# A change to a kernel

A Trainium2 kernel in raw Bass. Each change is traced through the code before it is run; then its result is given, and at the end why.

## The inputs

From the reference program:

~~~python
kernel_name = 'mk_adaln_d2_jaxref_r4_6a6db6'
~~~

The reference program's inputs, by name, type and shape:

~~~text
L0_attn_x: float32 [4, 1024, 256]
L0_attn_Wk: float32 [4, 128, 256]
L0_attn_Wq: float32 [4, 128, 256]
L0_attn_Wv: float32 [4, 128, 256]
L0_attn_W_out: float32 [256, 512]
L0_attn_b_out: float32 [256]
L0_ffn_weight: float32 [256, 256]
L0_ffn_bias: float32 [256]
L0_c: float32 [4, 256]
L0_wmod: float32 [256, 1536]
L1_attn_in_proj_w: float32 [256, 1024]
L1_attn_conv_w: float32 [512, 1, 4]
L1_attn_conv_b: float32 [512]
L1_attn_x_proj_w: float32 [512, 33]
L1_attn_dt_proj_w: float32 [1, 512]
L1_attn_dt_proj_b: float32 [512]
L1_attn_A_log: float32 [512, 16]
L1_attn_D_param: float32 [512]
L1_attn_c_proj_w: float32 [512, 256]
L1_ffn_wf: float32 [256, 256]
L1_ffn_uf: float32 [256, 256]
L1_ffn_bf: float32 [256]
L1_ffn_wi: float32 [256, 256]
L1_ffn_ui: float32 [256, 256]
L1_ffn_bi: float32 [256]
L1_ffn_wc: float32 [256, 256]
L1_ffn_uc: float32 [256, 256]
L1_ffn_bc: float32 [256]
L1_ffn_wo: float32 [256, 256]
L1_ffn_uo: float32 [256, 256]
L1_ffn_bo: float32 [256]
L1_ffn_in_c: float32 [256]
L1_c: float32 [4, 256]
L1_wmod: float32 [256, 1536]
~~~

## The kernel

This version passes the check below. Parts that the changes do not touch are left out, as marked.

~~~python
from contextlib import ExitStack, contextmanager
import concourse.bass as bass
from concourse import mybir
F32 = mybir.dt.float32
BF16 = mybir.dt.bfloat16
I32 = mybir.dt.int32
ALU = mybir.AluOpType
ACT = mybir.ActivationFunctionType
AX = mybir.AxisListType
P = 128
B, T, E = 4, 1024, 256
KE = E // P
J = T // P
HEADS = 4
DILATION = [1, 2, 4, 8]
DV = 128
NORM = DV ** -0.5
DI, NS = 512, 16
KD = DI // P
TAPS = 4
BLOCK = 32
HALF = 512
EPS = 1e-5
NEG = -1e30
ROWVECS = [(0, 2), (0, 3), (0, 4), (0, 5), (1, 2), (1, 5)]
GA0, SB0, CB0, GB0, GA1, GB1 = range(6)
COLVECS = [(0, 0, 1), (1, 0, 1), (1, 3, 4)]
PER_BATCH = {'pe': 222, 'act': 194, 'dve': 334, 'pool': 75, 'rows': 1, 'load': 2, 'rowload': 1, 'store': 1, 'xstore': 1}
PER_SCAN = {"pe": 8, "act": 6, "dve": 8, "pool": 4}
class Mark:
    def __init__(self, line, const, batch, scan):
        self.line, self.const, self.batch, self.scan = line, const, batch, scan
    def before(self, n):
        return Mark(self.line, self.const - n, self.batch, self.scan)
class Line:
    def __init__(self, clock, name, sem, step=1):
        self.clock, self.name, self.sem, self.step = clock, name, sem, step
        self.count = 0
        clock.lines.append(self)
    def tick(self, ins):
        ins.then_inc(self.sem, self.step)
        self.count += 1
        return self.now()
    def now(self):
        return Mark(self, self.count, self.clock.batch, self.clock.scan)
class Clock:
    def __init__(self, nc):
        self.nc, self.lines, self.batch, self.scan = nc, [], None, None
        self.idle, self.seen = {}, {}
    def value(self, mark):
# ... lines 51 to 55 left out
        return v * mark.line.step
    def wait(self, eng, *marks, alone=False):
        waited = False
        for m in marks:
            if m is None:
                continue
            key = (eng.engine, m.line.name, m.batch is not None, m.scan is not None)
            if self.seen.get(key, -1) >= m.const:
                continue
            self.seen[key] = m.const
            eng.wait_ge(m.line.sem, self.value(m))
            waited = True
            if eng is self.nc.sync:
                eng.sem_inc(self.idle[eng.engine], 1)
        if alone and waited and eng is not self.nc.sync:
            eng.sem_inc(self.idle[eng.engine], 1)
    def enter(self, kind, reg):
        if kind == "batch":
            self.batch = reg
        else:
            self.scan = reg
    @contextmanager
    def loop(self, kind, n):
        start = {line: line.count for line in self.lines}
        per = PER_BATCH if kind == "batch" else PER_SCAN
        self.seen = {}
        with self.nc.Fori(0, n) as i:
            self.enter(kind, i)
            yield i
            got = {line.name: line.count - start[line] for line in self.lines if line.count > start[line]}
            assert got == per, (kind, got)
            for line in start:
                line.count = start[line] + n * got.get(line.name, 0)
            self.enter(kind, None)
        self.seen = {}
def build(nc, d):
    with ExitStack() as ctx:
        def sb(name, shape, dt=F32):
            return ctx.enter_context(nc.sbuf_tensor(name, shape, dt))
        def semaphore(name):
            return ctx.enter_context(nc.semaphore(name))
        clock = Clock(nc)
        wait, ds = clock.wait, bass.ds
        pe, act, dve, pool, sp = nc.tensor, nc.scalar, nc.vector, nc.gpsimd, nc.sync
        PE, AC, DV_, PO = (Line(clock, n, semaphore("done_" + n)) for n in ("pe", "act", "dve", "pool"))
        for eng, n in ((pe, "pe"), (act, "act"), (dve, "dve"), (pool, "pool"), (sp, "sp")):
            clock.idle[eng.engine] = semaphore("idle_" + n)
        def dma_line(name):
            return Line(clock, name, semaphore("dma_" + name), 16)
        ps = ctx.enter_context(nc.psum_tensor("ps", [P, 8, HALF], F32))
        def load(name, shape, src, line, queue=sp, dt=F32):
            t = sb(name, shape, dt)
            return t, line.tick(queue.dma_start(t[:], src))
        w0, w1 = dma_line("w0"), dma_line("w1")
        wqT = sb("wqT", [P, HEADS, KE, DV])
        wkT = sb("wkT", [P, HEADS, KE, DV])
        wvT = sb("wvT", [P, HEADS, KE, DV])
        woT = sb("woT", [P, HEADS, E])
        ffnT = sb("ffnT", [P, KE, E])
        inw = sb("inw", [P, KE, 2 * DI])
        xpw = sb("xpw", [P, KD, 2 * NS])
        dtcol = sb("dtcol", [P, KD, P])
        cpw = sb("cpw", [P, KD, E])
        GATES = ["f", "i", "c", "o"]
        gw = {g: sb("gw" + g, [P, KE, E]) for g in GATES}
        gu = {g: sb("gu" + g, [P, KE, E]) for g in GATES}
        vecs = sb("vecs", [P, 64])
        VEC = {"conv": 0, "convb": 16, "dtb": 20, "D": 24, "bf": 28, "bi": 30, "bc": 32, "c0": 34, "dtw": 36, "dtx": 40}
        negA = sb("negA", [P, KD, NS])
        bias_rows = sb("bias_rows", [P, 3, E])
        identF = sb("identF", [P, P])
        identB = sb("identB", [P, P], BF16)
        maskf = sb("maskf", [P, P])
        masks = sb("masks", [P, HEADS, P], BF16)
        pick = sb("pick", [96, 2 * NS + 1, P], BF16)
        neghalf = sb("neghalf", [P, J])
        modT = sb("modT", [P, 12, B])
        modTb = [sb(f"modTb{l}", [P, n]) for l, n in enumerate((4, 8))]
# ... lines 134 to 136 left out
        xres = sb("xres", [P, J, E])
        cT = sb("cT", [P, KE, T])
# ... lines 139 to 145 left out
        arena = sb("arena", [P, 29200])
        used = [0]
        def carve(n):
            o = used[0]
            used[0] += n
            assert used[0] <= arena.shape[1], used[0]
            return arena[:, o:o + n]
        def rows_view(a):
            return a.rearrange("p (j e) -> p j e", e=E)
        hA_flat = carve(KE * T)
        hA = hA_flat.rearrange("p (k t) -> p k t", k=KE)
        xb_flat = carve(KD * (T + TAPS - 1) + 4)
# ... lines 158 to 160 left out
        sz_flat = carve(J * DI)
# ... lines 162 to 168 left out
        R = [ring[:, 2 * i * T:2 * (i + 1) * T] for i in range(5)]
        y2 = [a.rearrange("p (g d) -> p g d", g=J) for a in (xb_flat[:, 0:2 * T], R[0])]
        y2T = dt
        hnA, tmpA, pxA = rows_view(R[0]), rows_view(R[1]), rows_view(xb_flat[:, 0:2 * T])
        gates = {"f": xc[:, 0:2, :], "i": xc[:, 2:4, :],
                 "c": xb_flat[:, 2 * T:4 * T].rearrange("p (k t) -> p k t", k=KE)}
        hnB, hB, tmpB = rows_view(R[2]), R[3].rearrange("p (k t) -> p k t", k=KE), rows_view(R[4])
        qT, kT = R[4][:, 0:T], R[4][:, T:2 * T]
        xin, xrow = rows_view(hA_flat), rows_view(sz_flat[:, 2 * T:4 * T])
# ... lines 178 to 181 left out
        mod_d = nc.dram_tensor("mod_scratch", (B, 6, E), F32).ap()
        px_d = nc.dram_tensor("px_scratch", (B, T, E), F32).ap()
        xr_d = nc.dram_tensor("xr_scratch", (B, T, E), F32).ap()
        m = {}
        wm = arena[:, 0:2 * KE * 6 * E].rearrange("p (l k c) -> p l k c", l=2, k=KE)
        cTin = sb("cTin", [P, 2, KE, B])
        w0.tick(sp.dma_start(cTin[:], d["cT"]))
        w0.tick(sp.dma_start(wm, d["wmod"]))
        wn = arena[:, 8192:8192 + 2 * E].rearrange("p (j e) -> p j e", e=E)
        w0.tick(sp.dma_start(wn, d["ffn_w"]))
        w0.tick(sp.dma_start(vecs[:, 0:44], d["vecs"]))
        w0.tick(sp.dma_start(negA[:], d["A_log"]))
        m["first"] = w0.now()
        for t, n in ((wqT, "wqT"), (wkT, "wkT"), (wvT, "wvT"), (woT, "woT")):
            w1.tick(act.dma_start(t[:], d[n]))
        w1.tick(act.dma_start(bias_rows[:], d["bias_rows"].rearrange("(o a) e -> o a e", o=1).broadcast_to([P, 3, E])))
        w1.tick(act.dma_start(inw[:], d["inw"]))
        w1.tick(act.dma_start(xpw[:], d["xpw"]))
        w1.tick(act.dma_start(cpw[:], d["cpw"]))
        for g in GATES:
            w1.tick(act.dma_start(gw[g][:], d["w" + g]))
            w1.tick(act.dma_start(gu[g][:], d["u" + g]))
        m["weights"] = w1.now()
        z = PO.tick(pool.memset(identF[:], 0.0))
        z2 = PO.tick(pool.memset(pick[:], 0.0))
        PO.tick(pool.memset(neghalf[:], -0.5))
        wait(pool, z)
        idm = PO.tick(pool.affine_select(out=identF[:], in_=identF[:], compare_op=ALU.not_equal, fill=1.0, base=0,
                                         pattern=[[-1, P]], channel_multiplier=1))
        wait(pool, z2)
        for part in range(3):
            zp = PO.tick(pool.affine_select(out=pick[:, 0:2 * NS, :], in_=pick[:, 0:2 * NS, :], compare_op=ALU.not_equal, fill=1.0,
                                            base=-32 * part, pattern=[[-1, 2 * NS], [0, P]], channel_multiplier=1))
            wait(pool, zp)
        cp = None
        for h, dil in enumerate(DILATION):
            L = J // dil
            wait(pool, cp)
            k = PO.tick(pool.memset(maskf[:], 0.0))
            mk = maskf[:].rearrange("p (b l) -> p b l", l=L)
            for pattern, base, mult in (([[-L, P // L], [-1, L]], 0, 1), ([[L, P // L], [0, L]], L - 1, -1),
                                        ([[-L, P // L], [0, L]], 0, 1)):
                wait(pool, k)
                k = PO.tick(pool.affine_select(out=mk, in_=mk, compare_op=ALU.is_ge, fill=NEG, base=base,
                                               pattern=pattern, channel_multiplier=mult))
            wait(dve, k)
            cp = DV_.tick(dve.tensor_copy(masks[:, h, :], maskf[:]))
        wait(dve, idm)
        DV_.tick(dve.tensor_copy(identB[:], identF[:]))
        m["consts"] = (DV_.now(), PO.now())
        wait(act, m["first"])
        sc_ = AC.tick(act.activation(cTin[:], cTin[:], ACT.Silu))
        wait(pe, m["first"], sc_)
        modr = arena[0:B, 20000:20000 + 6 * E].rearrange("b (v e) -> b v e", e=E)
        pr = {}
        for n, (l, v) in enumerate(ROWVECS):
            for k in range(KE):
                x = pe.matmul(ps[0:B, n // 2, (n % 2) * E:(n % 2 + 1) * E], cTin[:, l, k, :],
                              wm[:, l, k, v * E:(v + 1) * E], start=(k == 0), stop=(k == KE - 1))
        pr = PE.tick(x)
        for v, (l, s, c) in enumerate(COLVECS):
            for w, idx in enumerate((s, c)):
                for kk in range(KE):
# ... lines 245 to 247 left out
                                      wm[:, l, k, idx * E + kk * P:idx * E + (kk + 1) * P], cTin[:, l, k, :],
                                      start=(k == 0), stop=(k == KE - 1))
        pc = PE.tick(x)
        wait(dve, pr)
        r = DV_.tick(dve.tensor_copy(modr, ps[0:B, 0:3, :].rearrange("b n (v e) -> b (n v) e", e=E)))
        msgn = arena[0:B, 22000:22000 + 6 * E].rearrange("b (v e) -> b v e", e=E)
        wait(dve, r)
        s = DV_.tick(dve.tensor_scalar(msgn, modr, 0.0, 2.0, ALU.is_ge, ALU.mult))
        wait(dve, s)
        s = DV_.tick(dve.tensor_scalar(msgn, msgn, -1.0, None, ALU.add))
        wait(dve, s)
        s = DV_.tick(dve.tensor_scalar(modr[:, CB0, :], modr[:, CB0, :], 1.0, None, ALU.add))
        for v in (GA0, GB0, GA1, GB1):
            s = DV_.tick(dve.tensor_tensor(modr[:, v, :], modr[:, v, :], msgn[:, v, :], ALU.mult))
        wait(dve, s)
        for v in (GA0, GB0, GA1, GB1):
            s = DV_.tick(dve.scalar_tensor_tensor(modr[:, v, :], modr[:, v, :], 0.25, msgn[:, v, :], ALU.max, ALU.mult))
        wait(sp, s)
        md = st = dma_line("store")
        md.tick(sp.dma_start(mod_d, modr))
        wait(dve, pc)
        s = DV_.tick(dve.tensor_copy(modT[:].rearrange("p c b -> p (c b)"), ps[:, 3, 0:12 * B]))
        wait(dve, s)
        for v in range(3):
            s = DV_.tick(dve.tensor_scalar(modT[:, v * 4 + 2:v * 4 + 4, :], modT[:, v * 4 + 2:v * 4 + 4, :], 1.0, None, ALU.add))
        ea = AC.tick(act.activation(negA[:], negA[:], ACT.Exp))
        wait(dve, ea)
        DV_.tick(dve.tensor_scalar(negA[:], negA[:], -1.0, None, ALU.mult))
        wait(dve, m["first"])
        for k in range(KE):
            DV_.tick(dve.tensor_copy(cT[:, k, :], vecs[:, VEC["c0"] + k:VEC["c0"] + k + 1].broadcast_to([P, T])))
        for k in range(KD):
            DV_.tick(dve.tensor_copy(dtcol[:, k, :], vecs[:, VEC["dtx"] + k:VEC["dtx"] + k + 1].broadcast_to([P, P])))
        def quantise(src, out, nblk, scr, after, result):
            wait(dve, *after)
            a = DV_.tick(dve.tensor_reduce(amax[:, 0:nblk], src, AX.X, ALU.max, apply_absolute_value=True))
            wait(dve, a)
            a = DV_.tick(dve.tensor_scalar(qsc[:, 0:nblk], amax[:, 0:nblk], 1.0 / 7.5, 1e-30, ALU.mult, ALU.max))
            wait(dve, a)
            a = DV_.tick(dve.reciprocal(qinv[:, 0:nblk], qsc[:, 0:nblk]))
            yield 1.5
            sc_b = qsc[:, 0:nblk].unsqueeze(2).broadcast_to([P, nblk, BLOCK])
            inv_b = qinv[:, 0:nblk].unsqueeze(2).broadcast_to([P, nblk, BLOCK])
            wait(dve, a)
            a = DV_.tick(dve.tensor_tensor(src, src, inv_b, ALU.mult))
            yield 1.5
            wait(dve, a)
            a = DV_.tick(dve.tensor_scalar(scr.bitcast(I32), src.bitcast(I32), 0x7F800000, None, ALU.bitwise_and))
            wait(dve, a)
            a = DV_.tick(dve.tensor_scalar(scr, scr, 1.0, 1.5 * 2 ** 20, ALU.max, ALU.mult))
            yield 1.5
            wait(dve, a)
            a = DV_.tick(dve.tensor_tensor(out, src, scr, ALU.add))
            yield 1.5
            wait(dve, a)
            a = DV_.tick(dve.tensor_tensor(out, out, scr, ALU.subtract))
            yield 1.5
            wait(dve, a)
            result["done"] = DV_.tick(dve.tensor_tensor(out, out, sc_b, ALU.mult))
        def row_stats(chain, src, after):
            stats, mv, veps, rstd = norm[chain]
            wait(dve, *after)
            for j in range(J):
                a = DV_.tick(dve.bn_stats(stats[:, j, :], src[:, j, :]))
            wait(dve, a, alone=True)
            for j in range(J):
                a = DV_.tick(dve.bn_aggr(mv[:, j, :], stats[:, j, :]))
            wait(dve, a)
            a = DV_.tick(dve.tensor_scalar(veps[:], mv[:, :, 1], EPS, None, ALU.add))
            wait(pool, a, alone=True)
            return PO.tick(pool.tensor_tensor(rstd[:], veps[:], neghalf[:], ALU.pow))
        def ln_columns(chain, src, hn, dst, banks, layer, col, after, done):
            r = row_stats(chain, src, after)
            _, mv, _, rstd = norm[chain]
            yield 2.5
            wait(dve, r)
            marks = []
            for j in range(J):
                marks.append(DV_.tick(dve.tensor_scalar(hn[:, j, :], src[:, j, :], mv[:, j, 0:1], rstd[:, j:j + 1],
                                                        ALU.subtract, ALU.mult)))
            yield 1.5
            freed = [None] * len(banks)
            n = 0
            for jh in range(2):
                wait(pe, marks[4 * jh + 3], *after)
                for k in range(KE):
                    q = banks[n % len(banks)]
                    wait(pe, freed[n % len(banks)])
                    for jj in range(4):
                        x = pe.transpose(ps[:, q, jj * P:(jj + 1) * P], hn[:, jh * 4 + jj, k * P:(k + 1) * P], identF[:])
                    x = PE.tick(x)
                    wait(act, x)
                    out = dst[:, k, :].rearrange("e (p j) -> e j p", j=J)[:, jh * 4:(jh + 1) * 4, :]
                    mod_ = modTb[layer]
                    a = AC.tick(act.activation(out, ps[:, q, :].rearrange("e (j p) -> e j p", j=4), ACT.Identity,
                                               bias=mod_[:, col + k:col + k + 1], scale=mod_[:, col + 2 + k:col + 3 + k]))
                    freed[n % len(banks)] = a
                    n += 1
                    yield
            done["ln" + chain] = a
        def add_branch(gate, res, tmp, q, bank, mark, after):
            wait(dve, mark, *after)
            two = slice(2 * q, 2 * q + 2)
            a = DV_.tick(dve.tensor_tensor(tmp[:, two, :], ps[:, bank, :].rearrange("p (j e) -> p j e", j=2),
                                           gate.broadcast_to([P, 2, E]), ALU.mult))
            wait(dve, a)
            return a, DV_.tick(dve.tensor_tensor(res[:, two, :], res[:, two, :], tmp[:, two, :], ALU.add))
        def bias_to_residual(gate, which, res, after):
            wait(pool, *after, alone=True)
            a = PO.tick(pool.tensor_tensor(gbias[:], rowmod[:, gate, :], bias_rows[:, which, :], ALU.mult))
            wait(pool, a, alone=True)
            return PO.tick(pool.tensor_tensor(res, res, gbias[:].unsqueeze(1).broadcast_to([P, J, E]), ALU.add))
        def everything():
            return PE.now(), AC.now(), DV_.now(), PO.now()
        wqd = arena[:, 9000:9000 + 2 * E]
        wscr = arena[:, 10000:10000 + 2 * E]
        v32 = lambda a: a.rearrange("p (n b) -> p n b", b=BLOCK)
        qd = {}
        for _ in quantise(v32(arena[:, 8192:8192 + 2 * E]), v32(wqd), 2 * E // BLOCK, v32(wscr), (m["first"],), qd):
            pass
        wait(pe, qd["done"])
        for k in range(KE):
            for jo in range(2):
                x = pe.transpose(ps[:, 4, (k * 2 + jo) * P:(k * 2 + jo + 1) * P],
                                 wqd[:, jo * E + k * P:jo * E + (k + 1) * P], identF[:])
        x = PE.tick(x)
        wait(dve, x)
        DV_.tick(dve.tensor_copy(ffnT[:].rearrange("p k e -> p (k e)"), ps[:, 4, :]))
        for eng in (pe, act, dve, pool, sp):
            wait(eng, m["weights"], md.now(), PE.now(), AC.now(), DV_.now(), PO.now())
        lx, ld, lr, sx = dma_line("rows"), dma_line("load"), dma_line("rowload"), dma_line("xstore")
        done = {}
        def load_rows(b, free):
            wait(sp, *free)
            lx.tick(sp.dma_start(xin, d["x"][ds(b, 1), :, :].rearrange("o (j p) e -> p (o j) e", p=P)))
        def chain_b(b, xfree):
            one = ds(b, 1)
            xloaded = lx.now()
            wait(sp, *xfree)
            ld.tick(sp.dma_start(xrow, d["x"][one, :, :].rearrange("o (p j) e -> p (o j) e", j=J)))
            ld.tick(sp.dma_start(rowmod[:], mod_d[one, 0:4, :].broadcast_to([P, 4, E])))
            loaded = ld.now()
            wait(dve, *xfree, alone=True)
            mt = DV_.tick(dve.tensor_copy(modTb[0][:], modT[:, 0:4, one].rearrange("p c o -> p (c o)")))
            wait(act, mt)
            yield
            yield from ln_columns("B", xin, hnB, hB, (0, 1, 2, 3), 0, 0, (xloaded, *xfree), done)
            bias0 = bias_to_residual(GA0, 0, xrow, (loaded,))
            q_ev = k_ev = e_ev = v_ev = att_ev = None
            wait(pe, done["lnB"])
            bankpair = lambda q, n: (ps[:, q, 0:n] if n <= HALF else ps[:, q:q + 2, :].rearrange("p a c -> p (a c)"))
            for h, dil in enumerate(DILATION):
                L = J // dil
# ... lines 401 to 456 left out
            for q in range(4):
                for j in (2 * q, 2 * q + 1):
                    hs = [h for h in range(HEADS) if j % DILATION[h] == 0]
                    for h in hs:
                        L = J // DILATION[h]
# ... lines 462 to 486 left out
            xd = rows_view(xd_flat)
            wait(pe, q_["done"])
            for k in range(KE):
                for jh in range(2):
# ... lines 491 to 494 left out
                    wait(act, x)
                    xt = AC.tick(act.activation(hB[:, k, jh * HALF:(jh + 1) * HALF], ps[:, bank, :], ACT.Copy))
                    yield
            wait(pe, xt)
            for q in range(4):
                for j in (2 * q, 2 * q + 1):
                    for k in range(KE):
# ... lines 502 to 506 left out
            one = ds(b, 1)
            wait(sp, done.get("resA"))
            lr.tick(sp.dma_start(rowmod1[:], mod_d[one, 4:5, :].broadcast_to([P, 1, E])))
            wait(dve, done.get("lnA"), alone=True)
            mt = DV_.tick(dve.tensor_copy(modTb[1][:], modT[:, 4:12, one].rearrange("p c o -> p (c o)")))
            wait(act, mt)
            yield from ln_columns("B", xrow, hnB, hB, (0, 1, 2, 3), 1, 0, (res,), done)
            wait(act, res, done.get("storedA"), done.get("lnA"))
            AC.tick(act.activation(xres[:], xrow, ACT.Copy))
        def mamba(b):
            first = everything()
            wait(dve, *first, st.now())
            pad = DV_.tick(dve.memset(xb_pad[:, :, 0:TAPS - 1], 0.0))
            wait(pe, *first)
            wait(act, *first, st.now())
            ev = [None] * 8
            for kd in range(KD):
                for c in range(2):
                    i = kd * 2 + c
                    bank = 4 + i % 4
                    wait(pe, ev[i - 4] if i >= 4 else None)
                    for k in range(KE):
                        x = pe.matmul(ps[:, bank, :], inw[:, k, kd * P:(kd + 1) * P], hB[:, k, c * HALF:(c + 1) * HALF],
# ... lines 530 to 547 left out
            def z_rows(g):
                bank = g % 4
                wait(pe, zev[g - 4] if g >= 4 else None)
                for k in range(KE):
                    x = pe.matmul(ps[:, bank, :], hB[:, k, g * P:(g + 1) * P], inw[:, k, DI:2 * DI],
# ... lines 553 to 610 left out
            def dt_and_u(kd):
                wait(dve, ln[kd // 2], rl, xcd)
                a = DV_.tick(dve.tensor_tensor(dt[:, kd, :], dt[:, kd, :], tb[:, kd, :], ALU.add))
                wait(dve, a)
                return a, DV_.tick(dve.tensor_tensor(u[:, kd, :], dt[:, kd, :], xc[:, kd, :], ALU.mult))
# ... lines 616 to 637 left out
            for pair in range(KD // 2):
# ... lines 639 to 682 left out
                def scan_pass(it, final):
# ... lines 684 to 687 left out
                    def scan(q, s, row, last, gone):
                        h = hbuf[row[1]][:, q, :]
                        wait(act, last, alone=True)
                        decay = AC.tick(act.activation(abuf[:, q, :], dt[:, tiles[q], :], ACT.Exp, scale=cols_(tiles[q], s)))
                        wait(pool, row[0], gone, alone=True)
                        inp = PO.tick(pool.tensor_tensor(h, u[:, tiles[q], :], bsb[:, row[1], :], ALU.mult))
                        wait(dve, decay, inp)
                        return inp, DV_.tick(dve.tensor_tensor_scan(h, abuf[:, q, :], h, 0.0, ALU.mult, ALU.add))
                    def product(q, parity, states, y):
                        wait(dve, states, row_c, y)
                        return DV_.tick(dve.tensor_tensor(gbuf[:, q, :], hbuf[parity][:, q, :], cps, ALU.mult))
                    for half in range(2):
# ... lines 700 to 705 left out
                        if not final:
                            wait(pe, copy_b, alone=True)
                            row_b = PE.tick(broadcast_row(6, s_ + 2))
                        in1, scan1 = scan(1, s_, (here, half), scan1, gone1)
# ... lines 710 to 716 left out
                        prod1 = product(1, half, scan1, y1)
                        wait(pe, prod1, alone=True)
                        if more:
                            row_c = PE.tick(broadcast_row(4, s_ + NS + 1))
# ... lines 721 to 726 left out
        def chain_a(b):
            wait(pe, *everything())
            wait(act, *everything())
            wait(dve, *everything())
            n = 0
            freed = [None, None]
# ... lines 733 to 744 left out
            wait(pe, yt)
            wait(dve, lr.now())
            for q in range(4):
                bank = 6 + q % 2
# ... lines 749 to 755 left out
                x = PE.tick(x)
                freed[q % 2], res = add_branch(rowmod1[:], xres, tmpA, q, bank, x, (yt,))
                yield
            wait(sp, res)
            done["resA"] = res
            done["storedA"] = sx.tick(sp.dma_start(xr_d[ds(b, 1), :, :].rearrange("o (p j) e -> p (o j) e", j=J), xres[:]))
            wait(pe, *freed)
            yield from ln_columns("A", xres, hnA, hA, (6, 7), 1, 4, (res,), done)
            wait(pe, done["lnA"])
            ev = []
            n = 0
            for g in "fic":
                for mt_ in range(KE):
                    for c in range(2):
                        bank = 6 + n % 2
                        wait(pe, ev[n - 2] if n >= 2 else None)
                        for w, src in ((gw[g], hA), (gu[g], cT)):
                            for k in range(KE):
# ... lines 774 to 803 left out
                yield
            wait(dve, a, a2)
            DV_.tick(dve.tensor_tensor(cT[:], cT[:], gates["i"], ALU.add))
            wait(sp, px)
            st.tick(sp.dma_start(px_d[ds(b, 1), :, :].rearrange("o (p j) e -> p (o j) e", j=J), pxA))
        def beside(other, main):
            due = 0.0
            for w in main:
                due += 0.7 if w is None else w
                while due >= 1:
                    due -= 1
                    next(other, None)
            for _ in other:
                pass
        load_rows(0, everything())
        beside(iter(()), chain_b(0, everything()))
        with clock.loop("batch", B - 1) as b:
            done.clear()
            load_rows(b + 1, everything())
            mamba(b)
            beside(chain_a(b), chain_b(b + 1, (*everything(), st.now())))
        mamba(B - 1)
        for _ in chain_a(B - 1):
            pass
        wait(pe, DV_.now(), AC.now())
        om = []
        for j in range(J):
            for k in range(KE):
                x = pe.matmul(ps[:, j // 2, (j % 2) * E:(j % 2 + 1) * E], cT[:, k, j:T:J], gu["o"][:, k, :],
                              start=(k == 0), stop=(k == KE - 1))
            if j % 2:
                om.append(PE.tick(x))
        fin = [dma_line(f"fin{i}") for i in range(B)]
        out_line = dma_line("out")
        stored = st.now()
        cu = ps[:, 0:4, :].rearrange("p q (j e) -> p (q j) e", j=2)
        wait(sp, stored, sx.now(), PE.now(), AC.now(), DV_.now(), PO.now())
        area = [arena[:, 4608 * i:4608 * (i + 1)] for i in range(B)]
        for i in range(B):
            pxb, xrb = rows_view(area[i][:, 0:2048]), rows_view(area[i][:, 2048:4096])
            fin[i].tick(sp.dma_start(pxb, px_d[i].rearrange("(p j) e -> p j e", j=J)))
            fin[i].tick(sp.dma_start(xrb, xr_d[i].rearrange("(p j) e -> p j e", j=J)))
            fin[i].tick(sp.dma_start(area[i][:, 4096:4096 + E], mod_d[i:i + 1, GB1, :].broadcast_to([P, E])))
        for i in range(B):
            pxb, xrb = rows_view(area[i][:, 0:2048]), rows_view(area[i][:, 2048:4096])
            g = area[i][:, 4096:4096 + E].unsqueeze(1).broadcast_to([P, J, E])
            wait(dve, fin[i].now(), *om)
            a = DV_.tick(dve.tensor_tensor(pxb, pxb, cu, ALU.add))
            wait(act, a)
            a = AC.tick(act.activation(pxb, pxb, ACT.Tanh))
            wait(pool, a, fin[i].now())
            a = PO.tick(pool.tensor_tensor(pxb, pxb, g, ALU.mult))
            wait(dve, a)
            a = DV_.tick(dve.tensor_tensor(xrb, xrb, pxb, ALU.add))
            wait(sp, a)
            out_line.tick(sp.dma_start(d["out"][i].rearrange("(p j) e -> p j e", j=J), xrb))
        wait(sp, out_line.now(), stored, sx.now())
def layout(inputs):
    import numpy as np
    a = {k: np.asarray(v) for k, v in inputs.items()}
    def cols(w):
        return w.reshape(-1, P, w.shape[-1]).transpose(1, 0, 2)
    def per_head(w):
        return w.transpose(0, 2, 1).reshape(HEADS, KE, P, DV).transpose(2, 0, 1, 3)
    def vec(v):
        return v.reshape(-1, P).T
    conv = a["L1_attn_conv_w"].reshape(KD, P, TAPS).transpose(1, 0, 2).reshape(P, KD * TAPS)
    out = {
        "x": a["L0_attn_x"],
        "cT": np.stack([cols(a["L0_c"].T), cols(a["L1_c"].T)], axis=1),
        "wmod": np.stack([cols(a["L0_wmod"]), cols(a["L1_wmod"])], axis=1),
        "ffn_w": cols(a["L0_ffn_weight"]),
        "vecs": np.concatenate([conv, vec(a["L1_attn_conv_b"]), vec(a["L1_attn_dt_proj_b"]), vec(a["L1_attn_D_param"]),
                                vec(a["L1_ffn_bf"]), vec(a["L1_ffn_bi"]), vec(a["L1_ffn_bc"]), vec(a["L1_ffn_in_c"]),
                                vec(a["L1_attn_dt_proj_w"][0]), vec(a["L1_attn_x_proj_w"][:, 2 * NS])], axis=1),
        "A_log": cols(a["L1_attn_A_log"]),
        "wqT": per_head(a["L0_attn_Wq"]), "wkT": per_head(a["L0_attn_Wk"]), "wvT": per_head(a["L0_attn_Wv"]),
        "woT": cols(a["L0_attn_W_out"].T),
        "bias_rows": np.stack([a["L0_attn_b_out"], a["L0_ffn_bias"], a["L1_ffn_bo"]]),
        "inw": cols(a["L1_attn_in_proj_w"]), "xpw": cols(a["L1_attn_x_proj_w"][:, :2 * NS]),
        "cpw": cols(a["L1_attn_c_proj_w"]),
    }
    for g in "fico":
        out["w" + g] = cols(a["L1_ffn_w" + g].T)
        out["u" + g] = cols(a["L1_ffn_u" + g].T)
    return {k: np.ascontiguousarray(v) for k, v in out.items()}
def kernel(**inputs):
# ... lines 891 to 895 left out
    for name, a in layout(inputs).items():
        arrays["in_" + name] = a
        d[name] = nc.dram_tensor("in_" + name, a.shape, F32, kind="ExternalInput").ap()
    d["out"] = nc.dram_tensor("out_x", (B, T, E), F32, kind="ExternalOutput").ap()
# ... lines 900 to 903 left out
~~~

## The check

Each version is built for the chip and then run in the instruction-level simulator with its race detector on. The run must end, and the outputs must be finite and agree with the reference within bounds. A version can fail by a data race, a semaphore race, a deadlock, NaN or inf, wrong values, a read of memory that it has not written, or a refusal by the build. The simulator fills memory that was never written with NaN and refuses most reads of bytes that still belong to an earlier tile.

## Change 1, to the kernel above

~~~diff
--- before.py
+++ after.py
@@ -106,7 +106,7 @@
         def load(name, shape, src, line, queue=sp, dt=F32):
             t = sb(name, shape, dt)
             return t, line.tick(queue.dma_start(t[:], src))
-        w0, w1 = dma_line("w0"), dma_line("w1")
+        w0, wsmall, w1, w2 = (dma_line(n) for n in ("w0", "wsmall", "w1", "w2"))
         wqT = sb("wqT", [P, HEADS, KE, DV])
         wkT = sb("wkT", [P, HEADS, KE, DV])
         wvT = sb("wvT", [P, HEADS, KE, DV])
@@ -125,7 +125,6 @@
         bias_rows = sb("bias_rows", [P, 3, E])
         identF = sb("identF", [P, P])
         identB = sb("identB", [P, P], BF16)
-        maskf = sb("maskf", [P, P])
         masks = sb("masks", [P, HEADS, P], BF16)
         pick = sb("pick", [96, 2 * NS + 1, P], BF16)
         neghalf = sb("neghalf", [P, J])
@@ -150,6 +149,8 @@
             used[0] += n
             assert used[0] <= arena.shape[1], used[0]
             return arena[:, o:o + n]
+        def v32(a):
+            return a.rearrange("p (n b) -> p n b", b=BLOCK)
         def rows_view(a):
             return a.rearrange("p (j e) -> p j e", e=E)
         hA_flat = carve(KE * T)
@@ -183,62 +184,59 @@
         px_d = nc.dram_tensor("px_scratch", (B, T, E), F32).ap()
         xr_d = nc.dram_tensor("xr_scratch", (B, T, E), F32).ap()
         m = {}
-        wm = arena[:, 0:2 * KE * 6 * E].rearrange("p (l k c) -> p l k c", l=2, k=KE)
+        lx, ld, lr = dma_line("rows"), dma_line("load"), dma_line("rowload")
+        st, sx, md = dma_line("store"), dma_line("xstore"), dma_line("mod")
+        done = {}
+        def load_rows(b, free):
+            wait(sp, *free)
+            lx.tick(sp.dma_start(xin, d["x"][ds(b, 1), :, :].rearrange("o (j p) e -> p (o j) e", p=P)))
+        after_hB = 2 * T + KD * (T + TAPS - 1) + 4
+        wm = arena[:, after_hB:after_hB + 2 * KE * 6 * E].rearrange("p (l k c) -> p l k c", l=2, k=KE)
+        modr = arena[0:B, after_hB + 24 * E:after_hB + 30 * E].rearrange("b (v e) -> b v e", e=E)
+        msgn = R[1][0:B, 0:6 * E].rearrange("b (v e) -> b v e", e=E)
+        wn, wqd, wscr = (xb_flat[:, 2 * E * i:2 * E * (i + 1)] for i in range(3))
+        maskf = R[0][:, 0:HEADS * P].rearrange("p (h m) -> p h m", h=HEADS)
         cTin = sb("cTin", [P, 2, KE, B])
         w0.tick(sp.dma_start(cTin[:], d["cT"]))
+        load_rows(0, ())
         w0.tick(sp.dma_start(wm, d["wmod"]))
-        wn = arena[:, 8192:8192 + 2 * E].rearrange("p (j e) -> p j e", e=E)
-        w0.tick(sp.dma_start(wn, d["ffn_w"]))
-        w0.tick(sp.dma_start(vecs[:, 0:44], d["vecs"]))
-        w0.tick(sp.dma_start(negA[:], d["A_log"]))
         m["first"] = w0.now()
+        wsmall.tick(sp.dma_start(vecs[:, 0:44], d["vecs"]))
+        wsmall.tick(sp.dma_start(negA[:], d["A_log"]))
+        wsmall.tick(sp.dma_start(wn.rearrange("p (j e) -> p j e", e=E), d["ffn_w"]))
+        m["small"] = wsmall.now()
         for t, n in ((wqT, "wqT"), (wkT, "wkT"), (wvT, "wvT"), (woT, "woT")):
             w1.tick(act.dma_start(t[:], d[n]))
         w1.tick(act.dma_start(bias_rows[:], d["bias_rows"].rearrange("(o a) e -> o a e", o=1).broadcast_to([P, 3, E])))
-        w1.tick(act.dma_start(inw[:], d["inw"]))
-        w1.tick(act.dma_start(xpw[:], d["xpw"]))
-        w1.tick(act.dma_start(cpw[:], d["cpw"]))
+        m["attention"] = w1.now()
+        w2.tick(act.dma_start(inw[:], d["inw"]))
+        w2.tick(act.dma_start(xpw[:], d["xpw"]))
+        w2.tick(act.dma_start(cpw[:], d["cpw"]))
         for g in GATES:
-            w1.tick(act.dma_start(gw[g][:], d["w" + g]))
-            w1.tick(act.dma_start(gu[g][:], d["u" + g]))
-        m["weights"] = w1.now()
+            w2.tick(act.dma_start(gw[g][:], d["w" + g]))
+            w2.tick(act.dma_start(gu[g][:], d["u" + g]))
+        m["weights"] = w2.now()
         z = PO.tick(pool.memset(identF[:], 0.0))
-        z2 = PO.tick(pool.memset(pick[:], 0.0))
         PO.tick(pool.memset(neghalf[:], -0.5))
+        zm = PO.tick(pool.memset(maskf, 0.0))
         wait(pool, z)
         idm = PO.tick(pool.affine_select(out=identF[:], in_=identF[:], compare_op=ALU.not_equal, fill=1.0, base=0,
                                          pattern=[[-1, P]], channel_multiplier=1))
-        wait(pool, z2)
-        for part in range(3):
-            zp = PO.tick(pool.affine_select(out=pick[:, 0:2 * NS, :], in_=pick[:, 0:2 * NS, :], compare_op=ALU.not_equal, fill=1.0,
-                                            base=-32 * part, pattern=[[-1, 2 * NS], [0, P]], channel_multiplier=1))
-            wait(pool, zp)
-        cp = None
-        for h, dil in enumerate(DILATION):
-            L = J // dil
-            wait(pool, cp)
-            k = PO.tick(pool.memset(maskf[:], 0.0))
-            mk = maskf[:].rearrange("p (b l) -> p b l", l=L)
-            for pattern, base, mult in (([[-L, P // L], [-1, L]], 0, 1), ([[L, P // L], [0, L]], L - 1, -1),
-                                        ([[-L, P // L], [0, L]], 0, 1)):
-                wait(pool, k)
+        k = zm
+        for step in range(3):
+            for h, dil in enumerate(DILATION):
+                L = J // dil
+                mk = maskf[:, h, :].rearrange("p (b l) -> p b l", l=L)
+                pattern, base, mult = (([[-L, P // L], [-1, L]], 0, 1), ([[L, P // L], [0, L]], L - 1, -1),
+                                       ([[-L, P // L], [0, L]], 0, 1))[step]
+                if h == 0:
+                    wait(pool, k)
                 k = PO.tick(pool.affine_select(out=mk, in_=mk, compare_op=ALU.is_ge, fill=NEG, base=base,
                                                pattern=pattern, channel_multiplier=mult))
-            wait(dve, k)
-            cp = DV_.tick(dve.tensor_copy(masks[:, h, :], maskf[:]))
-        wait(dve, idm)
-        DV_.tick(dve.tensor_copy(identB[:], identF[:]))
-        m["consts"] = (DV_.now(), PO.now())
+        masked = k
         wait(act, m["first"])
         sc_ = AC.tick(act.activation(cTin[:], cTin[:], ACT.Silu))
         wait(pe, m["first"], sc_)
-        modr = arena[0:B, 20000:20000 + 6 * E].rearrange("b (v e) -> b v e", e=E)
-        pr = {}
-        for n, (l, v) in enumerate(ROWVECS):
-            for k in range(KE):
-                x = pe.matmul(ps[0:B, n // 2, (n % 2) * E:(n % 2 + 1) * E], cTin[:, l, k, :],
-                              wm[:, l, k, v * E:(v + 1) * E], start=(k == 0), stop=(k == KE - 1))
-        pr = PE.tick(x)
         for v, (l, s, c) in enumerate(COLVECS):
             for w, idx in enumerate((s, c)):
                 for kk in range(KE):
@@ -248,36 +246,68 @@
                                       wm[:, l, k, idx * E + kk * P:idx * E + (kk + 1) * P], cTin[:, l, k, :],
                                       start=(k == 0), stop=(k == KE - 1))
         pc = PE.tick(x)
-        wait(dve, pr)
-        r = DV_.tick(dve.tensor_copy(modr, ps[0:B, 0:3, :].rearrange("b n (v e) -> b (n v) e", e=E)))
-        msgn = arena[0:B, 22000:22000 + 6 * E].rearrange("b (v e) -> b v e", e=E)
-        wait(dve, r)
-        s = DV_.tick(dve.tensor_scalar(msgn, modr, 0.0, 2.0, ALU.is_ge, ALU.mult))
-        wait(dve, s)
-        s = DV_.tick(dve.tensor_scalar(msgn, msgn, -1.0, None, ALU.add))
-        wait(dve, s)
-        s = DV_.tick(dve.tensor_scalar(modr[:, CB0, :], modr[:, CB0, :], 1.0, None, ALU.add))
-        for v in (GA0, GB0, GA1, GB1):
-            s = DV_.tick(dve.tensor_tensor(modr[:, v, :], modr[:, v, :], msgn[:, v, :], ALU.mult))
-        wait(dve, s)
-        for v in (GA0, GB0, GA1, GB1):
-            s = DV_.tick(dve.scalar_tensor_tensor(modr[:, v, :], modr[:, v, :], 0.25, msgn[:, v, :], ALU.max, ALU.mult))
-        wait(sp, s)
-        md = st = dma_line("store")
-        md.tick(sp.dma_start(mod_d, modr))
-        wait(dve, pc)
-        s = DV_.tick(dve.tensor_copy(modT[:].rearrange("p c b -> p (c b)"), ps[:, 3, 0:12 * B]))
-        wait(dve, s)
-        for v in range(3):
-            s = DV_.tick(dve.tensor_scalar(modT[:, v * 4 + 2:v * 4 + 4, :], modT[:, v * 4 + 2:v * 4 + 4, :], 1.0, None, ALU.add))
-        ea = AC.tick(act.activation(negA[:], negA[:], ACT.Exp))
-        wait(dve, ea)
-        DV_.tick(dve.tensor_scalar(negA[:], negA[:], -1.0, None, ALU.mult))
-        wait(dve, m["first"])
-        for k in range(KE):
-            DV_.tick(dve.tensor_copy(cT[:, k, :], vecs[:, VEC["c0"] + k:VEC["c0"] + k + 1].broadcast_to([P, T])))
-        for k in range(KD):
-            DV_.tick(dve.tensor_copy(dtcol[:, k, :], vecs[:, VEC["dtx"] + k:VEC["dtx"] + k + 1].broadcast_to([P, P])))
+        for n, (l, v) in enumerate(ROWVECS):
+            for k in range(KE):
+                x = pe.matmul(ps[0:B, n // 2, (n % 2) * E:(n % 2 + 1) * E], cTin[:, l, k, :],
+                              wm[:, l, k, v * E:(v + 1) * E], start=(k == 0), stop=(k == KE - 1))
+        pr = PE.tick(x)
+        def modulation_columns():
+            wait(dve, pc)
+            s = DV_.tick(dve.tensor_copy(modT[:].rearrange("p c b -> p (c b)"), ps[:, 3, 0:12 * B]))
+            wait(dve, s)
+            for v in range(3):
+                s = DV_.tick(dve.tensor_scalar(modT[:, v * 4 + 2:v * 4 + 4, :], modT[:, v * 4 + 2:v * 4 + 4, :], 1.0, None, ALU.add))
+            wait(dve, idm)
+            DV_.tick(dve.tensor_copy(identB[:], identF[:]))
+            wait(dve, pr)
+            return DV_.tick(dve.tensor_copy(modr, ps[0:B, 0:3, :].rearrange("b n (v e) -> b (n v) e", e=E)))
+        def modulation_rows(r):
+            wait(dve, r)
+            s = DV_.tick(dve.tensor_scalar(msgn, modr, 0.0, 2.0, ALU.is_ge, ALU.mult))
+            wait(dve, s)
+            s = DV_.tick(dve.tensor_scalar(msgn, msgn, -1.0, None, ALU.add))
+            wait(dve, s)
+            s = DV_.tick(dve.tensor_scalar(modr[:, CB0, :], modr[:, CB0, :], 1.0, None, ALU.add))
+            for v in (GA0, GB0, GA1, GB1):
+                s = DV_.tick(dve.tensor_tensor(modr[:, v, :], modr[:, v, :], msgn[:, v, :], ALU.mult))
+            wait(dve, s)
+            for v in (GA0, GB0, GA1, GB1):
+                s = DV_.tick(dve.scalar_tensor_tensor(modr[:, v, :], modr[:, v, :], 0.25, msgn[:, v, :], ALU.max, ALU.mult))
+            wait(sp, s)
+            m["mod0"] = md.tick(sp.dma_start(mod_d[:, 0:4, :], modr[:, 0:4, :]))
+            m["mod1"] = st.tick(sp.dma_start(mod_d[:, 4:6, :], modr[:, 4:6, :]))
+        def rest_of_start(r):
+            modulation_rows(r)
+            wait(dve, masked)
+            DV_.tick(dve.tensor_copy(masks[:], maskf))
+            yield
+            z = PO.tick(pool.memset(pick[:], 0.0))
+            wait(pool, z)
+            for part in range(3):
+                z = PO.tick(pool.affine_select(out=pick[:, 0:2 * NS, :], in_=pick[:, 0:2 * NS, :], compare_op=ALU.not_equal,
+                                               fill=1.0, base=-32 * part, pattern=[[-1, 2 * NS], [0, P]],
+                                               channel_multiplier=1))
+                wait(pool, z)
+            qd = {}
+            yield from quantise(v32(wn), v32(wqd), 2 * E // BLOCK, v32(wscr), (m["small"],), qd)
+            wait(pe, qd["done"])
+            for k in range(KE):
+                for jo in range(2):
+                    x = pe.transpose(ps[:, 6, (k * 2 + jo) * P:(k * 2 + jo + 1) * P],
+                                     wqd[:, jo * E + k * P:jo * E + (k + 1) * P], identF[:])
+            x = PE.tick(x)
+            wait(dve, x)
+            m["ffn"] = DV_.tick(dve.tensor_copy(ffnT[:].rearrange("p k e -> p (k e)"), ps[:, 6, :]))
+            yield
+            wait(act, m["small"])
+            ea = AC.tick(act.activation(negA[:], negA[:], ACT.Exp))
+            wait(dve, ea)
+            DV_.tick(dve.tensor_scalar(negA[:], negA[:], -1.0, None, ALU.mult))
+            for k in range(KE):
+                DV_.tick(dve.tensor_copy(cT[:, k, :], vecs[:, VEC["c0"] + k:VEC["c0"] + k + 1].broadcast_to([P, T])))
+            yield
+            for k in range(KD):
+                DV_.tick(dve.tensor_copy(dtcol[:, k, :], vecs[:, VEC["dtx"] + k:VEC["dtx"] + k + 1].broadcast_to([P, P])))
         def quantise(src, out, nblk, scr, after, result):
             wait(dve, *after)
             a = DV_.tick(dve.tensor_reduce(amax[:, 0:nblk], src, AX.X, ALU.max, apply_absolute_value=True))
@@ -316,7 +346,7 @@
             a = DV_.tick(dve.tensor_scalar(veps[:], mv[:, :, 1], EPS, None, ALU.add))
             wait(pool, a, alone=True)
             return PO.tick(pool.tensor_tensor(rstd[:], veps[:], neghalf[:], ALU.pow))
-        def ln_columns(chain, src, hn, dst, banks, layer, col, after, done):
+        def ln_columns(chain, src, hn, dst, banks, layer, col, after, done, one=None):
             r = row_stats(chain, src, after)
             _, mv, _, rstd = norm[chain]
             yield 2.5
@@ -325,6 +355,9 @@
             for j in range(J):
                 marks.append(DV_.tick(dve.tensor_scalar(hn[:, j, :], src[:, j, :], mv[:, j, 0:1], rstd[:, j:j + 1],
                                                         ALU.subtract, ALU.mult)))
+            if layer == 0:
+                mt = DV_.tick(dve.tensor_copy(modTb[0][:], modT[:, 0:4, one].rearrange("p c o -> p (c o)")))
+                wait(act, mt)
             yield 1.5
             freed = [None] * len(banks)
             n = 0
@@ -359,39 +392,18 @@
             return PO.tick(pool.tensor_tensor(res, res, gbias[:].unsqueeze(1).broadcast_to([P, J, E]), ALU.add))
         def everything():
             return PE.now(), AC.now(), DV_.now(), PO.now()
-        wqd = arena[:, 9000:9000 + 2 * E]
-        wscr = arena[:, 10000:10000 + 2 * E]
-        v32 = lambda a: a.rearrange("p (n b) -> p n b", b=BLOCK)
-        qd = {}
-        for _ in quantise(v32(arena[:, 8192:8192 + 2 * E]), v32(wqd), 2 * E // BLOCK, v32(wscr), (m["first"],), qd):
-            pass
-        wait(pe, qd["done"])
-        for k in range(KE):
-            for jo in range(2):
-                x = pe.transpose(ps[:, 4, (k * 2 + jo) * P:(k * 2 + jo + 1) * P],
-                                 wqd[:, jo * E + k * P:jo * E + (k + 1) * P], identF[:])
-        x = PE.tick(x)
-        wait(dve, x)
-        DV_.tick(dve.tensor_copy(ffnT[:].rearrange("p k e -> p (k e)"), ps[:, 4, :]))
-        for eng in (pe, act, dve, pool, sp):
-            wait(eng, m["weights"], md.now(), PE.now(), AC.now(), DV_.now(), PO.now())
-        lx, ld, lr, sx = dma_line("rows"), dma_line("load"), dma_line("rowload"), dma_line("xstore")
-        done = {}
-        def load_rows(b, free):
-            wait(sp, *free)
-            lx.tick(sp.dma_start(xin, d["x"][ds(b, 1), :, :].rearrange("o (j p) e -> p (o j) e", p=P)))
         def chain_b(b, xfree):
             one = ds(b, 1)
             xloaded = lx.now()
             wait(sp, *xfree)
             ld.tick(sp.dma_start(xrow, d["x"][one, :, :].rearrange("o (p j) e -> p (o j) e", j=J)))
+            yield
+            yield from ln_columns("B", xin, hnB, hB, (0, 1, 2, 3), 0, 0, (xloaded, *xfree), done, one)
+            if isinstance(b, int):
+                wait(sp, m["mod0"], m["mod1"])
+            wait(sp, done.get("resA"))
             ld.tick(sp.dma_start(rowmod[:], mod_d[one, 0:4, :].broadcast_to([P, 4, E])))
             loaded = ld.now()
-            wait(dve, *xfree, alone=True)
-            mt = DV_.tick(dve.tensor_copy(modTb[0][:], modT[:, 0:4, one].rearrange("p c o -> p (c o)")))
-            wait(act, mt)
-            yield
-            yield from ln_columns("B", xin, hnB, hB, (0, 1, 2, 3), 0, 0, (xloaded, *xfree), done)
             bias0 = bias_to_residual(GA0, 0, xrow, (loaded,))
             q_ev = k_ev = e_ev = v_ev = att_ev = None
             wait(pe, done["lnB"])
@@ -495,7 +507,7 @@
                     wait(act, x)
                     xt = AC.tick(act.activation(hB[:, k, jh * HALF:(jh + 1) * HALF], ps[:, bank, :], ACT.Copy))
                     yield
-            wait(pe, xt)
+            wait(pe, xt, m["ffn"] if isinstance(b, int) else None)
             for q in range(4):
                 for j in (2 * q, 2 * q + 1):
                     for k in range(KE):
@@ -756,9 +768,10 @@
                 x = PE.tick(x)
                 freed[q % 2], res = add_branch(rowmod1[:], xres, tmpA, q, bank, x, (yt,))
                 yield
-            wait(sp, res)
             done["resA"] = res
-            done["storedA"] = sx.tick(sp.dma_start(xr_d[ds(b, 1), :, :].rearrange("o (p j) e -> p (o j) e", j=J), xres[:]))
+            if not isinstance(b, int):
+                wait(sp, res)
+                done["storedA"] = sx.tick(sp.dma_start(xr_d[ds(b, 1), :, :].rearrange("o (p j) e -> p (o j) e", j=J), xres[:]))
             wait(pe, *freed)
             yield from ln_columns("A", xres, hnA, hA, (6, 7), 1, 4, (res,), done)
             wait(pe, done["lnA"])
@@ -804,8 +817,9 @@
                 yield
             wait(dve, a, a2)
             DV_.tick(dve.tensor_tensor(cT[:], cT[:], gates["i"], ALU.add))
-            wait(sp, px)
-            st.tick(sp.dma_start(px_d[ds(b, 1), :, :].rearrange("o (p j) e -> p (o j) e", j=J), pxA))
+            if not isinstance(b, int):
+                wait(sp, px)
+                st.tick(sp.dma_start(px_d[ds(b, 1), :, :].rearrange("o (p j) e -> p (o j) e", j=J), pxA))
         def beside(other, main):
             due = 0.0
             for w in main:
@@ -815,49 +829,75 @@
                     next(other, None)
             for _ in other:
                 pass
-        load_rows(0, everything())
-        beside(iter(()), chain_b(0, everything()))
+        first = chain_b(0, ())
+        next(first)
+        next(first)
+        rows_out = modulation_columns()
+        wait(pe, rows_out, m["attention"], idm)
+        wait(act, m["attention"])
+        wait(pool, m["attention"], alone=True)
+        beside(rest_of_start(rows_out), first)
+        for eng in (pe, act, dve, pool, sp):
+            wait(eng, m["small"], m["attention"], m["weights"], m["mod0"], m["mod1"], *everything())
         with clock.loop("batch", B - 1) as b:
             done.clear()
             load_rows(b + 1, everything())
             mamba(b)
             beside(chain_a(b), chain_b(b + 1, (*everything(), st.now())))
         mamba(B - 1)
+        fin = [dma_line(f"fin{i}") for i in range(B)]
+        out_line = dma_line("out")
+        dt_flat = dt.rearrange("p k t -> p (k t)")
+        pxs = [rows_view(a) for a in (sz_flat[:, 0:2 * T], R[2], R[4])] + [pxA]
+        xrs = [rows_view(a) for a in (sz_flat[:, 2 * T:4 * T], R[3], dt_flat[:, 0:2 * T])] + [xres]
+        gates1 = dt_flat[:, 2 * T:2 * T + B * E].rearrange("p (b e) -> p b e", b=B)
+        stored = (st.now(), sx.now())
+        wait(sp, *stored, *everything())
+        for i in range(B - 1):
+            fin[i].tick(sp.dma_start(pxs[i], px_d[i].rearrange("(p j) e -> p j e", j=J)))
+            if i < B - 2:
+                fin[i].tick(sp.dma_start(xrs[i], xr_d[i].rearrange("(p j) e -> p j e", j=J)))
         for _ in chain_a(B - 1):
             pass
+        wait(sp, done["resA"])
+        fin[B - 2].tick(sp.dma_start(xrs[B - 2], xr_d[B - 2].rearrange("(p j) e -> p j e", j=J)))
+        for i in range(B):
+            fin[i].tick(sp.dma_start(gates1[:, i, :], mod_d[i:i + 1, GB1, :].broadcast_to([P, E])))
         wait(pe, DV_.now(), AC.now())
         om = []
-        for j in range(J):
-            for k in range(KE):
-                x = pe.matmul(ps[:, j // 2, (j % 2) * E:(j % 2 + 1) * E], cT[:, k, j:T:J], gu["o"][:, k, :],
-                              start=(k == 0), stop=(k == KE - 1))
-            if j % 2:
-                om.append(PE.tick(x))
-        fin = [dma_line(f"fin{i}") for i in range(B)]
-        out_line = dma_line("out")
-        stored = st.now()
-        cu = ps[:, 0:4, :].rearrange("p q (j e) -> p (q j) e", j=2)
-        wait(sp, stored, sx.now(), PE.now(), AC.now(), DV_.now(), PO.now())
-        area = [arena[:, 4608 * i:4608 * (i + 1)] for i in range(B)]
-        for i in range(B):
-            pxb, xrb = rows_view(area[i][:, 0:2048]), rows_view(area[i][:, 2048:4096])
-            fin[i].tick(sp.dma_start(pxb, px_d[i].rearrange("(p j) e -> p j e", j=J)))
-            fin[i].tick(sp.dma_start(xrb, xr_d[i].rearrange("(p j) e -> p j e", j=J)))
-            fin[i].tick(sp.dma_start(area[i][:, 4096:4096 + E], mod_d[i:i + 1, GB1, :].broadcast_to([P, E])))
-        for i in range(B):
-            pxb, xrb = rows_view(area[i][:, 0:2048]), rows_view(area[i][:, 2048:4096])
-            g = area[i][:, 4096:4096 + E].unsqueeze(1).broadcast_to([P, J, E])
-            wait(dve, fin[i].now(), *om)
-            a = DV_.tick(dve.tensor_tensor(pxb, pxb, cu, ALU.add))
+        for half in range(2):
+            for j in range(half * J // 2, (half + 1) * J // 2):
+                for k in range(KE):
+                    x = pe.matmul(ps[:, j // 2, (j % 2) * E:(j % 2 + 1) * E], cT[:, k, j:T:J], gu["o"][:, k, :],
+                                  start=(k == 0), stop=(k == KE - 1))
+            om.append(PE.tick(x))
+        units = [(half, i) for half in range(2) for i in range(B)]
+        rows_of = lambda t, half: t[:, half * J // 2:(half + 1) * J // 2, :]
+        gated, on_dve = [None] * len(units), (5, 7)
+        tanh = []
+        for half, i in units:
+            x = rows_of(pxs[i], half)
+            wait(dve, fin[i].now(), om[half])
+            a = DV_.tick(dve.tensor_tensor(x, x, ps[:, 2 * half:2 * half + 2, :].rearrange("p q (j e) -> p (q j) e", j=2), ALU.add))
             wait(act, a)
-            a = AC.tick(act.activation(pxb, pxb, ACT.Tanh))
-            wait(pool, a, fin[i].now())
-            a = PO.tick(pool.tensor_tensor(pxb, pxb, g, ALU.mult))
-            wait(dve, a)
-            a = DV_.tick(dve.tensor_tensor(xrb, xrb, pxb, ALU.add))
+            tanh.append(AC.tick(act.activation(x, x, ACT.Tanh)))
+        def gate_unit(n, eng, line):
+            half, i = units[n]
+            x = rows_of(pxs[i], half)
+            wait(eng, tanh[n], fin[i].now(), alone=eng is pool)
+            gated[n] = line.tick(eng.tensor_tensor(x, x, gates1[:, i:i + 1, :].broadcast_to([P, J // 2, E]), ALU.mult))
+        for n in range(len(units)):
+            if n not in on_dve:
+                gate_unit(n, pool, PO)
+        for n, (half, i) in enumerate(units):
+            if n in (0, 3):
+                gate_unit(on_dve[n > 0], dve, DV_)
+            x, y = rows_of(pxs[i], half), rows_of(xrs[i], half)
+            wait(dve, gated[n])
+            a = DV_.tick(dve.tensor_tensor(y, y, x, ALU.add))
             wait(sp, a)
-            out_line.tick(sp.dma_start(d["out"][i].rearrange("(p j) e -> p j e", j=J), xrb))
-        wait(sp, out_line.now(), stored, sx.now())
+            out_line.tick(sp.dma_start(rows_of(d["out"][i].rearrange("(p j) e -> p j e", j=J), half), y))
+        wait(sp, out_line.now(), *stored)
 def layout(inputs):
     import numpy as np
     a = {k: np.asarray(v) for k, v in inputs.items()}
~~~

### Trace

1. Hunks in order.
 - DMA lines: w0 and w1 become w0, wsmall, w1 and w2.
 - `maskf` leaves its own tensor and becomes a four-head view of R[0]; `v32` moves.
 - The start is rewritten. `load_rows(0, ())` is issued at once. `wm` and `modr` sit at `after_hB`, `msgn` in R[1], and `wn/wqd/wscr` in `xb_flat`. Modulation is split between `modulation_columns`, `modulation_rows` and `rest_of_start`. The FFN transposes use bank 6, and mod_d is stored in two parts on `md` and `st`.
 - `ln_columns` gains the `modTb[0]` copy. `chain_b` loads `rowmod` after the layer norm and adds waits.
 - `chain_a` skips its two stores for an integer b.
 - The driver starts `chain_b(0, ())` early. The tail works in half tiles with `pxs`, `xrs` and `gates1`.

2. Do the loop counters still match PER_BATCH? In the loop b is a register value, so `not isinstance(b, int)` keeps one st tick and one sx tick. `ld` still ticks twice, `lx` and `lr` once. The modTb[0] copy is still one DVE tick, made only for layer 0. `md` does not tick in the loop. The counts agree.

3. Arena places. hA takes 0..2048. xb_flat has 4*1027+4 = 4112 columns, so `after_hB` = 6160. wm has 2*2*6*256 = 6144 columns, 6160..12304; modr is 12304..13840. `xrow` is sz_flat columns 2T..4T, and its load is now issued with xfree = (). Does wm overlap xrow? It would if sz_flat began at 6160, but the lines between xb_flat and sz_flat are left out. If xc and dt (4096 each) are carved there, sz begins at 14352 and all is clear. This stays open. `wn/wqd/wscr` use 1536 of xb_flat's 4112 columns; maskf uses 512 and msgn 1536 of 2048-column ring pieces.

4. Pool at the start. Ticks: identF memset 1, neghalf 2, maskf 3, identF select 4. `if h == 0: wait(pool, k)` waits for 3 at step 0, which also covers neghalf for the later `pow`. Step 1 waits for the last select of step 0 (tick 8), and step 2 for tick 12. Each select touches its own head. `masked` is tick 16, and DVE waits for it before copying masks. This closes.

5. PSUM at the start. Column matmuls go to bank 3, as the reader `ps[:, 3, 0:12 * B]` shows; row matmuls go to banks 0, 1 and 2. DVE reads bank 3 after `pc` while PE may write banks 0 to 2, which are different banks. `wait(pe, rows_out, m["attention"], idm)` precedes the layer-norm transposes into banks 0 to 3, and rows_out follows both DVE evacuations. The FFN transposes use bank 6, chain_a's bank, and no chain_a runs yet.

6. Emission order. The first `next(first)` issues the xrow load. The second runs `row_stats` up to `yield 2.5`: DVE statistics, then Pool pow, whose mark is r. Next `modulation_columns()` is emitted, then `beside(...)`. Its first trip resumes `first` as far as `yield 1.5`, and only then does due = 1.5 run the first piece of rest_of_start. So mod0 and mod1 exist before chain_b asks for them after four more yields. The first rest piece also issues the masks copy.

7. Who orders modT before the moved copy? In `modulation_columns`, `wait(dve, s)` stands after the modT copy; then come three `tensor_scalar(modT[:, v * 4 + 2:v * 4 + 4, :], ...)`, call them DVE ticks c+1, c+2 and c+3. Then `wait(dve, idm)` (Pool), the identB copy c+4, `wait(dve, pr)` (PE), and the modr copy c+5. No DVE wait for c+1 is there.
 Then `ln_columns` resumes: `wait(dve, r)`, eight normalising tensor_scalars c+6..c+13, and `dve.tensor_copy(modTb[0][:], modT[:, 0:4, one]...)`, c+14. This reads modT columns 2 and 3, which c+1 wrote in place.

8. Can one of those waits carry the order indirectly? r is Pool's pow, which waits for veps, a DVE tick before modulation_columns. pr is a PE mark behind m["first"] and the Silu, with no DVE predecessor. idm is a Pool memset and select. `wait(pe, rows_out, ...)` holds PE, not DVE. `modulation_rows` does begin with `wait(dve, r)` for c+5, but step 6 puts it after c+14. The removed code had `wait(dve, *xfree, alone=True)` just before this copy, with xfree = everything(), and the full start barrier. With xfree = () nothing replaces them.
 So this is a read after write on DVE with no semaphore. The Trainium skill, on VectorE, says that the drain does not make a same-engine read after write safe and that a semaphore or an intervening op removes the stale read. Here twelve ops intervene, so the value would probably be right, but no semaphore orders the pair. Elsewhere in the kernel DVE waits for its own marks, as in `product`'s wait for `states`, with other DVE work possible between.

9. Masks. The DVE copy into masks comes after rows_out, and PE's printed waits before attention include rows_out, marks[3], marks[7] and the ACT mark lnB; all the DVE ones precede the masks copy. A DVE evacuation of q or k inside the left-out attention lines could supply the order; this is open and secondary.

10. rowmod and bias. SP waits for mod0 and mod1 before reading mod_d; `loaded` counts both ld transfers, so Pool's wait covers xrow and rowmod. Pool waits for m["attention"], so bias_rows is present. In the loop, row_stats' DVE wait on xfree protects the rewrite of modTb[0], and SP's xfree wait still precedes the rowmod load. This holds.

11. FFN start. quantise waits for m["small"], then for each DVE mark; the PE transposes wait for qd["done"]; chain_b(0) makes PE wait for m["ffn"]. The 1.5 and the four layer-norm yields give 4.3, so the rest's quantise is well under way before attention. amax and qsc are shared with the later quantise, which comes after attention. No conflict shows.

12. Tail. pxs and the early xrs use sz, R[2], R[3] and R[4], which chain_b uses beside chain_a, so chain_a should not need them. dt is overwritten only after `wait(sp, done["resA"])`, behind the matmuls that read y2T. Output matmuls of half 0 fill banks 0 and 1; DVE reads them after om[0] while PE fills banks 2 and 3. gated[5] and gated[7] are issued at n = 0 and 3, before use. The last batch's pxA has its final writer partly left out.

13. Weighing. The one fault that the printed lines establish is step 8: the modT `+1` and the modTb[0] read are both on DVE with no wait between, on every schedule of the build. A race detector that wants same-engine waits would report it at the start of the run. Masks and the arena order are further possibilities of the same kind. If the detector accepts in-order DVE work, the rest looks sound. A data race is the forecast.

Verdict before the run: it fails with a data race (chance of passing: 36 in 100).

### Result

The version failed with a data race.

~~~text
RaceCondition: Single-core race (core 0)
READ(modT) without proper synchronization with prior op WRITE(modT) which is DVE instruction #19, but this READ is only synchronized with DVE instructions through #18.
Prior Instruction I-185 : DVE TensorScalarPtr wait:S[done_dve]>=18 out=[dt.float32@modT_set+8:[[48, 128], [1, 8]]] in=[dt.float32@modT_set+8:[[48, 128], [1, 8]], 1] op0=AluOpType.add reverse0=False op1=AluOpType.bypass reverse1=False apply_transpose=False is_tensor_scalar_addr=False is_scalar_tensor_tensor=False is_tensor_tensor_scan=False negate_second_output=False  update:S[done_dve]++1
Current Instruction I-207 : DVE TensorCopy out=[dt.float32@modTb0_set:[[4, 128], [1, 4]]] in=[dt.float32@modT_set:[[48, 128], [4, 4]]]  update:S[done_dve]++1
~~~

## Trying a fix

Steps 7 and 8 found this fault: write #19, I-185, is tick c+1 on `modT`, waiting for 18, and I-207 is the `modTb[0]` copy, ordered only through #18. DVE must wait for the last `+1`; `modulation_columns` still holds that mark in `s`.

~~~diff
--- before.py
+++ after.py
@@ -258,5 +258,5 @@
             for v in range(3):
                 s = DV_.tick(dve.tensor_scalar(modT[:, v * 4 + 2:v * 4 + 4, :], modT[:, v * 4 + 2:v * 4 + 4, :], 1.0, None, ALU.add))
-            wait(dve, idm)
+            wait(dve, idm, s)
             DV_.tick(dve.tensor_copy(identB[:], identF[:]))
             wait(dve, pr)
~~~

DVE now waits for tick c+3, hence for all three `+1` writes, before anything later in its queue, so the `modTb[0]` copy is ordered. No tick is added, no loop count moves, and the mark belongs to instructions already issued, so no deadlock follows. The risk is a second race hidden by this one: the masks order and the last batch's `pxA` rest partly on left-out lines. A pass is more likely than not. Chance of passing: 77 in 100.

The patched version passed the check.

The run confirms the cure: the pair now has a semaphore order, and no second fault shows in the check; the patched version was not run on a chip. The `identB` and `modr` copies, which do not read `modT`, now also wait for the three updates. `wait(dve, pr, s)` before the `modr` copy would order the read as well. The forecast's doubts about masks and `pxA` were guesses at left-out lines.

## Why change 1 failed

The rule behind the message: a read on DVE needs a semaphore wait or an explicit drain that covers the earlier DVE write to the same bytes; a place later in the queue is not enough. Before the change, the start barrier's DVE wait for `DV_.now()` supplied it, as the DVE waits inside the earlier `quantise` already had; for batch 0 the later `wait(dve, *xfree, alone=True)` emitted nothing, because `Clock.wait` skips marks that the engine has already waited for. On a chip the values are likely right even without it: the Trainium skill reports that one intervening DVE op removed the stale read, and twelve stand here.

The trace in hindsight. The forecast was right, by the right cause; steps 7 and 8 decided it. The masks doubt of step 9 and the arena doubt of step 3 rested on left-out lines; the repair touches neither, and the patched version passes the simulator, which settles both for the check and nothing about the chip. For masks the printed lines also hold `wait(pe, qd["done"])`, a DVE mark after that copy, but it is emitted only with the seventh piece of `rest_of_start`, after the layer norm's yields, so whether it precedes the first use depends on left-out lines. The shared `amax` in step 11 and the last `pxA` writer in step 12 also leaned on left-out lines and are settled the same way.

To carry over. When a start barrier is dropped and a read is moved, list the semaphore waits that stand before the read on the reading engine and compare them with the tick of every write to those bytes, in-place updates on the same engine included. With no explicit drain between, a wait for another engine's mark covers an earlier DVE write only if that engine had, directly or through others, waited for the write's tick or a later DVE tick before the marked instruction.
